# Deformable-convolution bottleneck with group norm, then a power-of-two-weight quantised bottleneck

A Trainium2 kernel in raw Bass, and a series of changes to it. Each change is traced through the code, then its result is given.

The four images are handled as two pairs (`b2`), with the two images of a pair on the two halves of the partitions in the middle layers. TensorE runs every convolution, the group-norm averaging matmuls, the transposes that spread maxima and the idle matmuls that fill its gaps; VectorE and ScalarE share statistics, normalisation, bilinear weights and quantisation, while GpSimd pads, cuts and masks. PSUM is split into three two-bank `slot` tensors and two one-bank `acc` tensors, with `small[b2]` naming the two banks of `slot[2]`. All ordering between engines is explicit: producers raise counting semaphores with `then_inc`, consumers use `wait_ge`, and VectorE orders its own dependent steps with `settle` on the `chain` semaphore.

## The inputs

The reference program's inputs, by name, type and shape:

~~~text
x: float32 [4, 256, 16, 16]
L0_conv_w1: float32 [64, 256, 1, 1]
L0_conv_gn1_scale: float32 [64]
L0_conv_gn1_bias: float32 [64]
L0_conv_w_off: float32 [27, 64, 3, 3]
L0_conv_b_off: float32 [27]
L0_conv_w2: float32 [64, 64, 3, 3]
L0_conv_gn2_scale: float32 [64]
L0_conv_gn2_bias: float32 [64]
L0_conv_w3: float32 [256, 64, 1, 1]
L0_conv_gn3_scale: float32 [256]
L0_conv_gn3_bias: float32 [256]
L1_conv_w1: float32 [64, 256, 1, 1]
L1_conv_peg_w: float32 [64, 1, 3, 3]
L1_conv_peg_b: float32 [64]
L1_conv_w2: float32 [64, 64, 3, 3]
L1_conv_w3: float32 [256, 64, 1, 1]
L1_conv_bn1_g: float32 [64]
L1_conv_bn1_b: float32 [64]
L1_conv_bn1_m: float32 [64]
L1_conv_bn1_v: float32 [64]
L1_conv_bn2_g: float32 [64]
L1_conv_bn2_b: float32 [64]
L1_conv_bn2_m: float32 [64]
L1_conv_bn2_v: float32 [64]
L1_conv_bn3_g: float32 [256]
L1_conv_bn3_b: float32 [256]
L1_conv_bn3_m: float32 [256]
L1_conv_bn3_v: float32 [256]
~~~

## The kernel

This version passes the check below.

~~~python
from contextlib import ExitStack
import concourse.bass as bass
from concourse import mybir
P = 128
B, C, H, W = 4, 256, 16, 16
HALVES = 2
B2 = B // HALVES
N = H * W
CB = 64
TAPS = 9
OFF = 3 * TAPS
OFF_ROWS = 32
CH = C // P
PIX = B2 * N
NQ = N // P
T = B2 * NQ
ROWS_Q = H // NQ
PER_SLOT = 3
TURNS = TAPS // PER_SLOT
TAPS_A = 5
BANK = 512
V_MAIN = BANK // CB
HP, WP = H + 2, W + 2
EPS = 1e-5
QMAX = float(2 ** 15 - 1)
LEAST_MAX = 1e-12
ROUND = 1.5 * 2.0 ** 23
SQRT2 = 1.4142135623730951
LEAST_POWER = 2.0 ** -14
F32 = mybir.dt.float32
BF16 = mybir.dt.bfloat16
I32 = mybir.dt.int32
U8 = mybir.dt.uint8
I8 = mybir.dt.int8
ALU = mybir.AluOpType
ACT = mybir.ActivationFunctionType
AX_X = mybir.AxisListType.X
(V_GN1S, V_GN1B, V_GN2S, V_GN2B, V_GN3S, V_GN3B, V_PEGB, V_BOFF, V_BNG, V_BNB, V_BNM, V_BNV) = (
    0, 1, 2, 3, 4, 8, 12, 13, 14, 18, 22, 26)
V_COLS = 30
Q_W1, Q_PEG, Q_W2, Q_W3 = 0, CH * CB, CH * CB + TAPS, CH * CB + TAPS + TAPS * CB
Q_COLS = Q_W3 + C
C_FOLD, C_COORD, C_ID, C_AVG8, C_DEV8 = 0, CB, CB + H, CB + H + P, CB + H + 2 * P
C_COLS = C_DEV8 + P
PIECES = ((0, 0, 0, 1), (0, 0, 1, 1), (0, 1, 0, 2), (1, 0, 0, 2), (1, 1, 0, 2))
IDLE = (7, 2, 4, 4, 7, 4, 1, 8, 6, 4, 4, 4, 4, 5, 0, 2, 0, 3)
def build(nc, x, first, pairs, consts, woff, grid, w2, w3, wq, out):
    with ExitStack() as ctx:
        def sb(name, shape, dt=F32):
            return ctx.enter_context(nc.sbuf_tensor(name, shape, dt))
        def ps(name, shape):
            return ctx.enter_context(nc.psum_tensor(name, shape, F32))
        def sem(name):
            return ctx.enter_context(nc.semaphore(name))
        x_sb = sb("x_sb", [P, CH, B2, HALVES, N])
        first_sb = sb("first_sb", [P, CH * CB + V_COLS])
        w1_sb = first_sb[:, 0:CH * CB].rearrange("p (c o) -> p c o", c=CH)
        vec = first_sb[:, CH * CB:CH * CB + V_COLS]
        consts_sb = sb("consts_sb", [P, C_COLS])
        pairs_sb = sb("pairs_sb", [P, 2 * P])
        avg2, dev2 = pairs_sb[:, 0:P], pairs_sb[:, P:2 * P]
        ident = consts_sb[:, C_ID:C_ID + P]
        avg8 = consts_sb[:, C_AVG8:C_AVG8 + P]
        dev8 = consts_sb[:, C_DEV8:C_DEV8 + P]
        fold = consts_sb[:, C_FOLD:C_FOLD + CB]
        coord = consts_sb[:, C_COORD:C_COORD + H]
        woff_sb = sb("woff_sb", [P, TAPS, CB])
        grid_sb = sb("grid_sb", [CB, PIX])
        w2_sb = sb("w2_sb", [P, TAPS * CB])
        w3_sb = sb("w3_sb", [P, HALVES, C])
        wq_sb = sb("wq_sb", [P, Q_COLS])
        wq_mag = sb("wq_mag", [P, Q_COLS])
        wq_sign = sb("wq_sign", [P, Q_COLS])
        wqb = sb("wqb", [P, Q_COLS], BF16)
        pegq = sb("pegq", [P, TAPS, CB], BF16)
        feat = sb("feat", [P, B2, HP, WP])
        feat_flat = sb("feat_flat", [P, PIX])
        om_sb = sb("om_sb", [P, PIX])
        omt_sb = sb("omt_sb", [P, B2, NQ, HALVES, OFF_ROWS])
        mask = sb("mask", [P, B2, NQ, HALVES, TAPS])
        hats = sb("hats", [P, T, HALVES, 2, TAPS, H])
        g_rows = [sb(f"g_rows{i}", [P, TAPS, H, W]) for i in range(3)]
        g_cols = [[sb(f"g_cols{b2}{h}", [P, TAPS * NQ, NQ, P]) for h in range(HALVES)] for b2 in range(B2)]
        v_sb = sb("v_sb", [P, B, NQ, TAPS, CB])
        feat2 = sb("feat2", [P, B2, N])
        y0 = sb("y0", [P, CH, B2, HALVES, N])
        act = sb("act", [P, B2, N])
        quot, res = (g_cols[0][h][:].rearrange("p k q n -> p (k q n)")[:, 0:CH * PIX * HALVES].rearrange(
            "p (c b h n) -> p c b h n", c=CH, b=B2, h=HALVES) for h in range(HALVES))
        n1_hi = sb("n1_hi", [P, CH, B2, HALVES, N], BF16)
        n1_lo = sb("n1_lo", [P, CH, B2, HALVES, N], BF16)
        pads = [sb(f"pad{i}", [P, B2, HALVES, HP, WP], BF16) for i in range(2)]
        n4 = sb("n4", [P, B2, HALVES, N], BF16)
        raw = sb("raw", [P, B2, N])
        zeros = sb("zeros", [P, BANK], BF16)
        zero_sb = sb("zero_sb", [P, 1])
        eps_sb = sb("eps_sb", [P, 1])
        stats = sb("stats", [P, B2, 4, 6])
        mv = sb("mv", [P, B2, 4, 2])
        var = sb("var", [P, B2, 4])
        dev_sb = sb("dev_sb", [P, B2, 4])
        std = sb("std", [P, B2, 4])
        rstd = sb("rstd", [P, B2, 4])
        gn_scale = sb("gn_scale", [P, B2, 4])
        mean_gamma = sb("mean_gamma", [P, B2, 4])
        gn_bias = sb("gn_bias", [P, B2, 4])
        bn_std = sb("bn_std", [P, 4])
        bn_inv = sb("bn_inv", [P, 4])
        bn_off = sb("bn_off", [P, 4])
        piece_max = sb("piece_max", [P, B2, 4])
        mx = sb("mx", [P, 5, B2])
        unused = sb("unused", [P, P])
        first_max = sb("first_max", [P, 5])
        first_scale = sb("first_scale", [P, 5])
        q_inv = sb("q_inv", [P, 5])
        q_scale = sb("q_scale", [P, 5])
        q_floor = sb("q_floor", [P, 1])
        bn_minus = sb("bn_minus", [P, 2])
        bn_mul = sb("bn_mul", [P, 4])
        slot = [ps(f"slot{i}", [P, 2 * BANK]) for i in range(3)]
        acc = [ps(f"acc{b2}", [P, BANK]) for b2 in range(B2)]
        small = [slot[2][:, BANK * b2:BANK * b2 + BANK] for b2 in range(B2)]
        first_in, pairs_in, consts_in, woff_in, grid_in, w2_in, w3_in, wq_in, stored = (
            sem(n) for n in ("first_in", "pairs_in", "consts_in", "woff_in", "grid_in", "w2_in", "w3_in", "wq_in", "stored"))
        x_in = [[sem(f"x_in{b2}{c}") for c in range(CH)] for b2 in range(B2)]
        zeros_ready = sem("zeros_ready")
        pads_zero = sem("pads_zero")
        bn_var_ready = sem("bn_var_ready")
        bn_std_ready = sem("bn_std_ready")
        conv1_done = sem("conv1_done")
        mv_ready = sem("mv_ready")
        sums_done = sem("sums_done")
        sq_ready = sem("sq_ready")
        sq_done = sem("sq_done")
        var_ready = sem("var_ready")
        std_ready = sem("std_ready")
        gn_ready = sem("gn_ready")
        means_ready = sem("means_ready")
        feat_ready = sem("feat_ready")
        flat_ready = sem("flat_ready")
        om_done = sem("om_done")
        om_ready = sem("om_ready")
        om_rest_ready = sem("om_rest_ready")
        omt_done = sem("omt_done")
        omt_ready = sem("omt_ready")
        mask_ready = sem("mask_ready")
        diff_ready = sem("diff_ready")
        abs_ready = sem("abs_ready")
        hats_made = sem("hats_made")
        hats_cut = sem("hats_cut")
        hats_ready = sem("hats_ready")
        v_done = sem("v_done")
        v_ready = sem("v_ready")
        g_ready = sem("g_ready")
        turned = sem("turned")
        g_copied = sem("g_copied")
        sampled = sem("sampled")
        feat2_ready = sem("feat2_ready")
        conv3_done = sem("conv3_done")
        norm3_ready = sem("norm3_ready")
        half_read = sem("half_read")
        sign_ready = sem("sign_ready")
        wq_ready = sem("wq_ready")
        placed = sem("placed")
        max_ready = sem("max_ready")
        max_spread = sem("max_spread")
        relu_ready = sem("relu_ready")
        quot_ready = sem("quot_ready")
        lo_ready = sem("lo_ready")
        hi_ready = sem("hi_ready")
        qconv_done = sem("qconv_done")
        bn_mul_ready = sem("bn_mul_ready")
        raw_ready = sem("raw_ready")
        act_ready = sem("act_ready")
        sum_ready = sem("sum_ready")
        half_ready = sem("half_ready")
        res_ready = sem("res_ready")
        chain = sem("dve_chain")
        block = ctx.enter_context(nc.Block())
        def window(tile, b2, k):
            dy, dx = k // 3, k % 3
            return tile[:, b2, dy:dy + H, dx:dx + W]
        def inner(tile, b2):
            return tile[:, b2, 1:1 + H, 1:1 + W]
        def image(t):
            return t.rearrange("p (y x) -> p y x", y=H)
        def rows(h):
            return slice(CB * h, CB * h + CB)
        def flat(t):
            return t.rearrange("p h n -> p (h n)")
        x_v = x.rearrange("(h b) (c p) n -> b c p h n", h=HALVES, c=CH)
        out_v = out.rearrange("(h b) (c p) n -> b c p h n", h=HALVES, c=CH)
        @block.sync
        def _(sp):
            sp.dma_start(first_sb[:], first).then_inc(first_in, 16)
            sp.dma_start(x_sb[:, 1, 0], x_v[0, 1]).then_inc(x_in[0][1], 16)
            sp.dma_start(pairs_sb[:], pairs).then_inc(pairs_in, 16)
            for c in range(CH):
                sp.dma_start(x_sb[:, c, 1], x_v[1, c]).then_inc(x_in[1][c], 16)
            sp.dma_start(woff_sb[:], woff).then_inc(woff_in, 16)
            sp.dma_start(grid_sb[:], grid).then_inc(grid_in, 16)
            sp.dma_start(consts_sb[:], consts).then_inc(consts_in, 16)
            sp.dma_start(w2_sb[:], w2).then_inc(w2_in, 16)
            sp.dma_start(wq_sb[:], wq).then_inc(wq_in, 16)
            sp.dma_start(w3_sb[:], w3).then_inc(w3_in, 16)
            for i, (c, b2, h, n) in enumerate(PIECES):
                sp.wait_ge(res_ready, i + 1)
                if i == len(PIECES) - 1:
                    sp.wait_ge(half_ready, 1)
                sp.dma_start(out_v[b2, c, :, h:h + n], res[:, c, b2, h:h + n]).then_inc(stored, 16)
            sp.wait_ge(stored, 16 * len(PIECES))
        @block.gpsimd
        def _(pool):
            nc.gpsimd.memset(feat[:], 0.0).then_inc(pads_zero, 1)
            for t in pads:
                nc.gpsimd.memset(t[:], 0.0).then_inc(pads_zero, 1)
            for b2 in range(B2):
                pool.wait_ge(feat_ready, b2 + 1)
                nc.gpsimd.tensor_copy(image(feat_flat[:, N * b2:N * b2 + N]), inner(feat, b2)).then_inc(flat_ready, 1)
            for t in range(T):
                if t == 0:
                    pool.wait_ge(hats_made, 1)
                else:
                    pool.wait_ge(abs_ready, t)
                    v = hats[:, t].rearrange("p h a k y -> p (h a k y)")
                    nc.gpsimd.tensor_scalar(v, v, 1.0, 1.0, ALU.min, ALU.subtract).then_inc(hats_cut, 1)
                    pool.wait_ge(hats_cut, t)
                pool.wait_ge(mask_ready, t // NQ + 1)
                nc.gpsimd.tensor_tensor(hats[:, t, :, 1], hats[:, t, :, 1],
                                        mask[:, t // NQ, t % NQ].unsqueeze(3).to_broadcast([P, HALVES, TAPS, H]),
                                        ALU.mult).then_inc(hats_ready, 1)
            pool.wait_ge(wq_ready, 1)
            nc.gpsimd.tensor_tensor(
                pegq[:], fold.unsqueeze(1).to_broadcast([P, TAPS, CB]),
                wqb[:, Q_PEG:Q_PEG + TAPS].unsqueeze(2).to_broadcast([P, TAPS, CB]), ALU.mult).then_inc(placed, 1)
        @block.tensor
        def _(pe):
            def idle(n, bank):
                for _ in range(n):
                    nc.tensor.matmul(bank, zeros[:, 0:P], zeros[:], start=True, stop=True)
            spare = slot[1][:, BANK:2 * BANK]
            pe.wait_ge(zeros_ready, 1)
            idle(IDLE[0], spare)
            def conv1(b2):
                for c in range(CH):
                    pe.wait_ge(x_in[b2][c], 16)
                    for h in range(HALVES):
                        mm = nc.tensor.matmul(acc[b2][rows(h), 0:N], w1_sb[:, c, :], x_sb[:, c, b2, h, :],
                                              start=(c == 0), stop=(c == CH - 1))
                mm.then_inc(conv1_done, 1)
            def pair_sums(n, b2):
                pe.wait_ge(mv_ready, n)
                nc.tensor.matmul(small[b2][:, 0:2], avg2, mv[:, b2, 0, :], start=True, stop=True)
                nc.tensor.matmul(small[b2][:, 4:5], dev2, mv[:, b2, 0, 0:1], start=True, stop=True
                                 ).then_inc(sums_done, 1)
            pe.wait_ge(first_in, 16)
            conv1(0)
            idle(IDLE[1], spare)
            pe.wait_ge(pairs_in, 16)
            pair_sums(1, 0)
            conv1(1)
            idle(IDLE[2], spare)
            def om_step(b2, s):
                for p in range(2):
                    k = s + TAPS_A * p
                    if k < TAPS:
                        mm = nc.tensor.matmul(slot[0][CB * p:CB * p + CB, BANK * b2:BANK * b2 + N],
                                              woff_sb[:, k, :], window(feat, b2, k), start=(s == 0),
                                              stop=(k in (TAPS_A - 1, TAPS - 1)))
                return mm
            def om_turn(b2):
                pe.wait_ge(om_ready, b2 + 1)
                pe.wait_ge(om_rest_ready, b2 + 1)
                for q in range(NQ):
                    at = N * b2 + P * q
                    mm = nc.tensor.matmul(slot[1][:, BANK * b2 + CB * q:BANK * b2 + CB * q + CB],
                                          om_sb[:, at:at + P], fold, start=True, stop=True)
                mm.then_inc(omt_done, 1)
            pe.wait_ge(woff_in, 16)
            for b2 in range(B2):
                pe.wait_ge(feat_ready, b2 + 1)
                for s in range(TAPS_A):
                    mm = om_step(b2, s)
                    if b2 == 0 and s == 0:
                        pair_sums(2, 1)
                    if b2 == 1 and s == 1:
                        pe.wait_ge(consts_in, 16)
                        om_turn(0)
                mm.then_inc(om_done, 1)
            v_banks = [small[0], small[1], acc[0][:], acc[1][:]]
            pe.wait_ge(w2_in, 16)
            def make_v(i):
                b2, q, h = i // 4, i // 2 % 2, i % 2
                pe.wait_ge(flat_ready, b2 + 1)
                if i >= 4:
                    pe.wait_ge(v_ready, i - 3)
                at = N * b2 + P * q
                lhs = feat_flat[rows(h), at:at + P]
                nc.tensor.matmul(v_banks[i % 4], lhs, w2_sb[rows(h), 0:BANK], start=True, stop=True
                                 ).then_inc(v_done, 1)
            def make_last_v(i):
                b2, q, h = i // 4, i // 2 % 2, i % 2
                at = BANK * h + CB * (i // 2)
                return nc.tensor.matmul(slot[0][:, at:at + CB], feat_flat[rows(h), N * b2 + P * q:N * b2 + P * q + P],
                                        w2_sb[rows(h), BANK:TAPS * CB], start=True, stop=True)
            make_v(0)
            make_v(1)
            om_turn(1)
            make_last_v(0)
            make_last_v(1)
            for i in range(2, 2 * T):
                make_v(i)
                mm = make_last_v(i)
            mm.then_inc(v_done, 1)
            slot_of = (1, 2, 0)
            def turn(i):
                pe.wait_ge(g_ready, i + 1)
                for j in range(TURNS):
                    if i == 0:
                        pe.wait_ge(v_ready, (1, 6, 2 * T + 1)[j])
                    else:
                        pe.wait_ge(g_copied, TURNS * (i - 1) + j + 1)
                    for k in range(PER_SLOT * j, PER_SLOT * j + PER_SLOT):
                        for q in range(NQ):
                            at = P * (NQ * (k - PER_SLOT * j) + q)
                            mm = nc.tensor.transpose(slot[slot_of[j]][:, at:at + P],
                                                     g_rows[i % 3][:, k, ROWS_Q * q:ROWS_Q * q + ROWS_Q, :], ident)
                    mm.then_inc(turned, 1)
            def sample(b2, first_tap, last_tap):
                for k in range(first_tap, last_tap + 1):
                    pe.wait_ge(g_copied, TURNS * (4 * b2 + 3) + k // PER_SLOT + 1)
                    for q in range(NQ):
                        for h in range(HALVES):
                            mm = nc.tensor.matmul(
                                acc[b2][rows(h), 0:N], v_sb[:, B2 * h + b2, q, k, :],
                                g_cols[b2][h][:, NQ * k + q].rearrange("p a n -> p (a n)"),
                                start=(k == 0 and q == 0), stop=(k == TAPS - 1 and q == NQ - 1))
                return mm
            for i in range(5):
                turn(i)
            sample(0, 0, 2)
            turn(5)
            sample(0, 3, 5)
            turn(6)
            sample(0, 6, 8).then_inc(sampled, 1)
            turn(7)
            def conv3(b2):
                pe.wait_ge(feat2_ready, b2 + 1)
                for c in range(CH):
                    for h in range(HALVES):
                        mm = nc.tensor.matmul(slot[c][:, BANK * b2 + N * h:BANK * b2 + N * h + N],
                                              w3_sb[:, h, P * c:P * c + P], feat2[:, b2, :],
                                              start=True, stop=True)
                    mm.then_inc(conv3_done, 1)
            def eight_means(b2):
                pe.wait_ge(mv_ready, 4 + 2 * b2)
                nc.tensor.matmul(acc[0][:, 0:4], dev8, mv[:, b2, :, 0], start=True, stop=True)
                nc.tensor.matmul(acc[0][:, 16:20], avg8, mv[:, b2, :, 1], start=True, stop=False,
                                 skip_group_check=True)
                nc.tensor.matmul(small[b2][:, 8:12], avg8, mv[:, b2, :, 0], start=True, stop=True
                                 ).then_inc(sums_done, 1)
            def eight_vars(b2):
                pe.wait_ge(sq_ready, b2 + 1)
                nc.tensor.matmul(acc[0][:, 16:20], avg8, dev_sb[:, b2, :], start=False, stop=True,
                                 skip_group_check=True
                                 ).then_inc(sq_done, 1)
            def spread_max(n, b2):
                pe.wait_ge(max_ready, B2 * (n - 1) + b2 + 1)
                nc.tensor.transpose(small[b2][:, P:2 * P], mx[:, n, b2:b2 + 1].to_broadcast([P, P]), ident
                                    ).then_inc(max_spread, 1)
            sample(1, 0, 0)
            pe.wait_ge(g_copied, TURNS * (2 * T - 1) + 2)
            pair_sums(3, 0)
            sample(1, 1, 3)
            pe.wait_ge(w3_in, 16)
            conv3(0)
            sample(1, 4, 5)
            eight_means(0)
            sample(1, 6, 6)
            eight_vars(0)
            sample(1, 7, 8).then_inc(sampled, 1)
            idle(IDLE[3], spare)
            pair_sums(5, 1)
            idle(IDLE[4], spare)
            conv3(1)
            spread_max(1, 0)
            idle(IDLE[5], acc[1][:])
            eight_means(1)
            idle(IDLE[6], acc[1][:])
            eight_vars(1)
            idle(IDLE[7], acc[1][:])
            spread_max(1, 1)
            idle(IDLE[8], spare)
            for b2 in range(B2):
                for part, ready in ((n1_lo, lo_ready), (n1_hi, hi_ready)):
                    if part is n1_hi or b2 == 1:
                        idle(IDLE[14 + (part is n1_hi) + 2 * b2 - 1], spare)
                    for c in range(CH):
                        pe.wait_ge(ready, CH * b2 + c + 1)
                        for h in range(HALVES):
                            mm = nc.tensor.matmul(acc[b2][rows(h), 0:N], wqb[:, Q_W1 + CB * c:Q_W1 + CB * c + CB],
                                                  part[:, c, b2, h, :], start=(part is n1_lo and c == 0),
                                                  stop=(part is n1_hi and c == CH - 1))
                mm.then_inc(qconv_done, 1)
                if b2 == 1:
                    spread_max(2, 0)
                    idle(IDLE[17], spare)
                    spread_max(2, 1)
            idle(IDLE[9], spare)
            def parts_ready(n, b2):
                pe.wait_ge(lo_ready, CH * B2 + HALVES * (B2 * (n - 2) + b2 + 1))
                pe.wait_ge(hi_ready, CH * B2 + HALVES * (B2 * (n - 2) + b2 + 1))
            def window_conv(weights, pad, n):
                for b2 in range(B2):
                    parts_ready(n, b2)
                    for k in range(TAPS):
                        for h in range(HALVES):
                            mm = nc.tensor.matmul(acc[b2][rows(h), 0:N], weights(k), window(pad[:, b2], h, k),
                                                  start=(k == 0), stop=(k == TAPS - 1))
                    mm.then_inc(qconv_done, 1)
                spread_max(n + 1, 0)
                idle(IDLE[10 + 2 * (n - 2)], spare)
                spread_max(n + 1, 1)
                idle(IDLE[11 + 2 * (n - 2)], spare)
            pe.wait_ge(placed, 1)
            window_conv(lambda k: pegq[:, k, :], pads[0], 2)
            window_conv(lambda k: wqb[:, Q_W2 + CB * k:Q_W2 + CB * k + CB], pads[1], 3)
            for c in range(CH):
                for b2 in range(B2):
                    parts_ready(4, b2)
                    nc.tensor.matmul(slot[c][:, BANK * b2:BANK * b2 + BANK], wqb[:, Q_W3 + P * c:Q_W3 + P * c + P],
                                     flat(n4[:, b2]), start=True, stop=True).then_inc(qconv_done, 1)
        @block.scalar
        def _(a):
            a.dma_start(x_sb[:, 0, 0], x_v[0, 0]).then_inc(x_in[0][0], 16)
            nc.scalar.preload_act_table(ACT.Sqrt)
            a.wait_ge(bn_var_ready, 1)
            nc.scalar.activation(bn_std[:], bn_std[:], ACT.Sqrt).then_inc(bn_std_ready, 1)
            def root(done, b2):
                a.wait_ge(var_ready, done)
                nc.scalar.activation(std[:, b2, 0:1], var[:, b2, 0:1], ACT.Sqrt, bias=eps_sb[:, 0:1]
                                     ).then_inc(std_ready, 1)
            def normalise(done, b2, dst, src, ready):
                a.wait_ge(gn_ready, 2 * done)
                nc.scalar.activation(dst, src, ACT.Relu, bias=gn_bias[:, b2, 0:1], scale=gn_scale[:, b2, 0:1]
                                     ).then_inc(ready, 1)
            root(1, 0)
            a.wait_ge(pads_zero, 1)
            normalise(1, 0, inner(feat, 0), image(acc[0][:, 0:N]), feat_ready)
            root(2, 1)
            normalise(2, 1, inner(feat, 1), image(acc[1][:, 0:N]), feat_ready)
            def copy_om_rest(b2):
                a.wait_ge(om_done, b2 + 1)
                nc.scalar.activation(om_sb[CB:P, N * b2:N * b2 + N], slot[0][CB:P, BANK * b2:BANK * b2 + N],
                                     ACT.Copy).then_inc(om_rest_ready, 1)
            def make_mask(b2):
                a.wait_ge(omt_ready, b2 + 1)
                nc.scalar.activation(mask[:, b2], omt_sb[:, b2, :, :, 2 * TAPS:OFF], ACT.Sigmoid
                                     ).then_inc(mask_ready, 1)
            def copy_omt(b2):
                a.wait_ge(omt_done, b2 + 1)
                nc.scalar.activation(omt_sb[:, b2].rearrange("p q h o -> p (q h o)"),
                                     slot[1][:, BANK * b2:BANK * b2 + NQ * CB], ACT.Copy).then_inc(omt_ready, 1)
                make_mask(b2)
            def distance(t):
                a.wait_ge(diff_ready, t)
                v = hats[:, t].rearrange("p h a k y -> p (h a k y)")
                nc.scalar.activation(v, v, ACT.Abs).then_inc(abs_ready, 1)
            v_banks = [small[0], small[1], acc[0][:], acc[1][:]]
            def copy_v(i):
                b2, q, h = i // 4, i // 2 % 2, i % 2
                a.wait_ge(v_done, i + 1)
                nc.scalar.activation(v_sb[:, B2 * h + b2, q, 0:V_MAIN, :].rearrange("p k o -> p (k o)"),
                                     v_banks[i % 4], ACT.Copy).then_inc(v_ready, 1)
            copy_om_rest(0)
            nc.scalar.preload_act_table(ACT.Sigmoid)
            make_mask(0)
            copy_om_rest(1)
            copy_v(0)
            distance(1)
            copy_v(1)
            copy_omt(1)
            for i in range(2, 2 * T):
                copy_v(i)
                if i in (4, 5):
                    distance(i - 2)
            a.wait_ge(v_done, 2 * T + 1)
            for h in range(HALVES):
                last = nc.scalar.activation(v_sb[:, B2 * h:B2 * h + B2, :, V_MAIN, :],
                                            slot[0][:, BANK * h:BANK * h + T * CB].rearrange(
                                                "p (b q o) -> p b q o", b=B2, q=NQ), ACT.Copy)
            last.then_inc(v_ready, 1)
            def copy_g(i):
                t, h = i // HALVES, i % HALVES
                for j in range(TURNS):
                    a.wait_ge(turned, TURNS * i + j + 1)
                    per = PER_SLOT * NQ
                    nc.scalar.activation(g_cols[t // NQ][h][:, per * j:per * j + per, t % NQ, :],
                                         slot[(1, 2, 0)[j]][:, 0:per * P].rearrange("p (k n) -> p k n", k=per),
                                         ACT.Copy).then_inc(g_copied, 1)
            for i in range(2 * T):
                copy_g(i)
                if i == 4:
                    a.wait_ge(wq_in, 16)
                    nc.scalar.activation(wq_sign[:], wq_sb[:], ACT.Sign).then_inc(sign_ready, 1)
            nc.scalar.preload_act_table(ACT.Sqrt)
            def norm3(b2):
                a.wait_ge(gn_ready, 2 * (4 + 2 * b2))
                for i in (0, 1, 2):
                    c, h = i // HALVES, i % HALVES
                    if c == 1:
                        a.wait_ge(half_read, b2 + 1)
                    nc.scalar.activation(y0[:, c, b2, h, :], slot[c][:, BANK * b2 + N * h:BANK * b2 + N * h + N],
                                         ACT.Identity, bias=gn_bias[:, b2, i:i + 1], scale=gn_scale[:, b2, i:i + 1]
                                         ).then_inc(norm3_ready, 1)
            def relu0(b2):
                a.wait_ge(sum_ready, 4 * b2 + 4)
                nc.scalar.activation(flat(y0[:, 0, b2]), flat(y0[:, 0, b2]), ACT.Relu).then_inc(relu_ready, 1)
            def root4(b2):
                a.wait_ge(sums_done, 4 + 2 * b2)
                nc.scalar.activation(dev_sb[:, b2, :], acc[0][:, 0:4], ACT.Square).then_inc(sq_ready, 1)
                a.wait_ge(sq_done, b2 + 1)
                nc.scalar.activation(std[:, b2, :], acc[0][:, 16:20], ACT.Sqrt, bias=eps_sb[:, 0:1]
                                     ).then_inc(std_ready, 1)
            root(3, 0)
            normalise(3, 0, feat2[:, 0, :], acc[0][:, 0:N], feat2_ready)
            root4(0)
            norm3(0)
            root(4, 1)
            normalise(5, 1, feat2[:, 1, :], acc[1][:, 0:N], feat2_ready)
            relu0(0)
            root4(1)
            norm3(1)
            relu0(1)
            def high_part(dst, src, done):
                a.wait_ge(quot_ready, done)
                nc.scalar.activation(dst, src, ACT.Copy, scale=256.0).then_inc(hi_ready, 1)
            def byte(t, n, dt):
                return t.bitcast(dt).rearrange("p (n e) -> p n e", e=4)[:, :, n]
            for b2 in range(B2):
                for c in range(CH):
                    high_part(flat(n1_hi[:, c, b2]), byte(flat(quot[:, c, b2]), 1, I8), CH * b2 + c + 1)
            q2 = quot[:, 0, 0].rearrange("p b n -> p (b n)")
            def high_parts(n, dst):
                for b2 in range(B2):
                    for h in range(HALVES):
                        src = byte(q2[rows(h), N * b2:N * b2 + N], 1, I8)
                        high_part(dst(b2, h), image(src) if n < 4 else src, CH * B2 + B2 * (n - 2) + b2 + 1)
            a.wait_ge(pads_zero, 3)
            for n in (2, 3):
                high_parts(n, lambda b2, h: inner(pads[n - 2][CB:P, b2], h))
                for b2 in range(B2):
                    a.wait_ge(raw_ready, B2 * (n - 2) + b2 + 1)
                    nc.scalar.activation(act[:, b2, :], raw[:, b2, :], ACT.Relu, bias=bn_off[:, n - 2:n - 1]
                                         ).then_inc(act_ready, 1)
            high_parts(4, lambda b2, h: n4[CB:P, b2, h, :])
            for i, (c, b2, h, n) in enumerate(PIECES):
                a.wait_ge(sum_ready, 4 * B2 + i + 1)
                if i == len(PIECES) - 1:
                    n = 1
                piece = flat(res[:, c, b2, h:h + n])
                nc.scalar.activation(piece, piece, ACT.Relu, bias=bn_off[:, 2 + c:3 + c]).then_inc(res_ready, 1)
        @block.vector
        def _(dve):
            count = [0]
            def settle(ins):
                count[0] += 1
                ins.then_inc(chain, 1)
                dve.wait_ge(chain, count[0])
            tt, ts, stt = nc.vector.tensor_tensor, nc.vector.tensor_scalar, nc.vector.scalar_tensor_tensor
            nc.vector.memset(zeros[:], 0.0).then_inc(zeros_ready, 1)
            nc.vector.memset(eps_sb[:], EPS)
            nc.vector.memset(zero_sb[:], 0.0)
            dve.wait_ge(first_in, 16)
            ts(bn_std[:], vec[:, V_BNV:V_BNV + 4], EPS, None, ALU.add).then_inc(bn_var_ready, 1)
            def moments(b2):
                settle(nc.vector.bn_stats(stats[:, b2, 0, :], acc[b2][:, 0:N]))
                nc.vector.bn_aggr(mv[:, b2, 0, :], stats[:, b2, 0, :]).then_inc(mv_ready, 1)
            def pair_var(done, b2):
                dve.wait_ge(sums_done, done)
                ts(var[:, b2, 0:1], small[b2][:, 4:5], small[b2][:, 4:5], small[b2][:, 1:2], ALU.mult, ALU.add
                   ).then_inc(var_ready, 1)
            def pair_scale(done, b2, gamma, beta):
                settle(tt(mean_gamma[:, b2, 0:1], small[b2][:, 0:1], vec[:, gamma:gamma + 1], ALU.mult))
                dve.wait_ge(std_ready, done)
                settle(nc.vector.reciprocal(rstd[:, b2, 0:1], std[:, b2, 0:1]))
                tt(gn_scale[:, b2, 0:1], rstd[:, b2, 0:1], vec[:, gamma:gamma + 1], ALU.mult).then_inc(gn_ready, 1)
                stt(gn_bias[:, b2, 0:1], mean_gamma[:, b2, 0:1], rstd[:, b2, 0:1], vec[:, beta:beta + 1], ALU.mult,
                    ALU.subtract, reverse1=True).then_inc(gn_ready, 1)
            dve.wait_ge(conv1_done, 1)
            moments(0)
            pair_var(1, 0)
            pair_scale(1, 0, V_GN1S, V_GN1B)
            dve.wait_ge(conv1_done, 2)
            moments(1)
            pair_var(2, 1)
            pair_scale(2, 1, V_GN1S, V_GN1B)
            def add_grid(b2):
                dve.wait_ge(om_done, b2 + 1)
                stt(om_sb[0:CB, N * b2:N * b2 + N], slot[0][0:CB, BANK * b2:BANK * b2 + N],
                    vec[0:CB, V_BOFF:V_BOFF + 1], grid_sb[:, N * b2:N * b2 + N], ALU.add, ALU.add
                    ).then_inc(om_ready, 1)
            def differences(t):
                dve.wait_ge(omt_ready, t // NQ + 1)
                return tt(hats[:, t].rearrange("p h a k y -> p h (a k) y"),
                          omt_sb[:, t // NQ, t % NQ, :, 0:2 * TAPS].unsqueeze(3).to_broadcast(
                              [P, HALVES, 2 * TAPS, H]),
                          coord.unsqueeze(1).unsqueeze(1).to_broadcast([P, HALVES, 2 * TAPS, H]), ALU.subtract)
            def make_hats(t):
                v = hats[:, t].rearrange("p h a k y -> p (h a k y)")
                settle(ts(v.bitcast(I32), v.bitcast(I32), 0x7FFFFFFF, None, ALU.bitwise_and))
                ts(v, v, 1.0, 1.0, ALU.min, ALU.subtract).then_inc(hats_made, 1)
            def make_g(i):
                t, h = i // HALVES, i % HALVES
                dve.wait_ge(hats_ready, t + 1)
                if i >= 3:
                    dve.wait_ge(turned, TURNS * (i - 2))
                tt(g_rows[i % 3][:], hats[:, t, h, 1].unsqueeze(3).to_broadcast([P, TAPS, H, W]),
                   hats[:, t, h, 0].unsqueeze(2).to_broadcast([P, TAPS, H, W]), ALU.mult).then_inc(g_ready, 1)
            dve.wait_ge(grid_in, 16)
            dve.wait_ge(consts_in, 16)
            add_grid(0)
            dve.wait_ge(omt_done, 1)
            nc.vector.tensor_copy(omt_sb[:, 0].rearrange("p q h o -> p (q h o)"), slot[1][:, 0:NQ * CB]
                                  ).then_inc(omt_ready, 1)
            last = differences(0)
            add_grid(1)
            settle(last)
            make_hats(0)
            differences(1).then_inc(diff_ready, 1)
            make_g(0)
            for t in (2, 3):
                differences(t).then_inc(diff_ready, 1)
            for i in range(1, 2 * T):
                make_g(i)
            dve.wait_ge(bn_std_ready, 1)
            settle(nc.vector.reciprocal(bn_std[:], bn_std[:]))
            settle(tt(bn_inv[:], bn_std[:], vec[:, V_BNG:V_BNG + 4], ALU.mult))
            settle(tt(bn_off[:], bn_inv[:], vec[:, V_BNM:V_BNM + 4], ALU.mult))
            settle(tt(bn_off[:], vec[:, V_BNB:V_BNB + 4], bn_off[:], ALU.subtract))
            settle(stt(bn_off[:, 0:1], bn_inv[:, 0:1], vec[:, V_PEGB:V_PEGB + 1], bn_off[:, 0:1], ALU.mult, ALU.add))
            settle(ts(bn_minus[:], bn_off[:, 0:2], -1.0, None, ALU.mult))
            dve.wait_ge(wq_in, 16)
            settle(ts(wq_mag[:].bitcast(I32), wq_sb[:].bitcast(I32), 0x7FFFFFFF, None, ALU.bitwise_and))
            settle(ts(wq_mag[:], wq_mag[:], 1e-20, SQRT2, ALU.add, ALU.mult))
            settle(ts(wq_mag[:].bitcast(I32), wq_mag[:].bitcast(I32), 0x7F800000, None, ALU.bitwise_and))
            settle(ts(wq_mag[:], wq_mag[:], LEAST_POWER, 1.0, ALU.max, ALU.min))
            dve.wait_ge(sign_ready, 1)
            tt(wqb[:], wq_mag[:], wq_sign[:], ALU.mult).then_inc(wq_ready, 1)
            def eight_moments(b2):
                for c in range(CH):
                    dve.wait_ge(conv3_done, CH * b2 + c + 1)
                    for h in range(HALVES):
                        last = nc.vector.bn_stats(stats[:, b2, HALVES * c + h, :],
                                                  slot[c][:, BANK * b2 + N * h:BANK * b2 + N * h + N])
                    settle(last)
                    for i in range(HALVES * c, HALVES * c + HALVES):
                        last = nc.vector.bn_aggr(mv[:, b2, i, :], stats[:, b2, i, :])
                last.then_inc(mv_ready, 1)
            def eight_scale(b2):
                dve.wait_ge(sums_done, 4 + 2 * b2)
                tt(mean_gamma[:, b2, :], small[b2][:, 8:12], vec[:, V_GN3S:V_GN3S + CH * HALVES], ALU.mult
                   ).then_inc(means_ready, 1)
                dve.wait_ge(std_ready, 4 + 2 * b2)
                settle(nc.vector.reciprocal(rstd[:, b2, :], std[:, b2, :]))
                tt(gn_scale[:, b2, :], rstd[:, b2, :], vec[:, V_GN3S:V_GN3S + CH * HALVES], ALU.mult
                   ).then_inc(gn_ready, 1)
                dve.wait_ge(means_ready, b2 + 1)
                settle(tt(dev_sb[:, b2, :], rstd[:, b2, :], mean_gamma[:, b2, :], ALU.mult))
                tt(gn_bias[:, b2, :], vec[:, V_GN3B:V_GN3B + CH * HALVES], dev_sb[:, b2, :], ALU.subtract
                   ).then_inc(gn_ready, 1)
            def norm3(b2):
                dve.wait_ge(gn_ready, 2 * (4 + 2 * b2))
                ts(y0[:, 1, b2, 1, :], slot[1][:, BANK * b2 + N:BANK * b2 + 2 * N], gn_scale[:, b2, 3:4],
                   gn_bias[:, b2, 3:4], ALU.mult, ALU.add).then_inc(half_read, 1)
            def residual(b2):
                for i, normed in ((3, 0), (0, 1), (1, 2), (2, 3)):
                    c, h = i // HALVES, i % HALVES
                    if normed:
                        dve.wait_ge(norm3_ready, 3 * b2 + normed)
                    else:
                        dve.wait_ge(half_read, b2 + 1)
                    last = nc.vector.tensor_tensor_reduce(y0[:, c, b2, h, :], y0[:, c, b2, h, :], x_sb[:, c, b2, h, :],
                                                          1.0, 0.0, ALU.add, ALU.max, piece_max[:, b2, i:i + 1])
                    last.then_inc(sum_ready, 1)
                dve.wait_ge(sum_ready, 4 * b2 + 4)
                nc.vector.tensor_reduce(mx[:, 1, b2:b2 + 1], piece_max[:, b2, :], AX_X, ALU.max
                                        ).then_inc(max_ready, 1)
                return ts(flat(y0[:, 1, b2]), flat(y0[:, 1, b2]), 0.0, None, ALU.max)
            def first_half_max(n, floor):
                dve.wait_ge(max_spread, B2 * (n - 1) + 1)
                settle(nc.vector.tensor_reduce(first_max[:, n:n + 1], small[0][:, P:2 * P], AX_X, ALU.max))
                settle(ts(first_scale[:, n:n + 1], first_max[:, n:n + 1], floor, 1.0 / QMAX, ALU.max, ALU.mult))
            def make_scale(n):
                dve.wait_ge(max_spread, B2 * (n - 1) + 2)
                settle(nc.vector.tensor_tensor_reduce(unused[:], small[1][:, P:2 * P],
                                                      zero_sb[:].to_broadcast([P, P]), 1.0 / QMAX,
                                                      first_scale[:, n:n + 1], ALU.add, ALU.max,
                                                      q_scale[:, n:n + 1]))
                settle(nc.vector.reciprocal(q_inv[:, n:n + 1], q_scale[:, n:n + 1]))
            dve.wait_ge(sampled, 1)
            moments(0)
            pair_var(3, 0)
            pair_scale(3, 0, V_GN2S, V_GN2B)
            eight_moments(0)
            eight_scale(0)
            norm3(0)
            dve.wait_ge(sampled, 2)
            moments(1)
            pair_var(5, 1)
            pair_scale(5, 1, V_GN2S, V_GN2B)
            residual(0)
            eight_moments(1)
            first_half_max(1, LEAST_MAX)
            eight_scale(1)
            norm3(1)
            last = residual(1)
            settle(last)
            make_scale(1)
            def quotient(n, dst, src):
                ts(dst, src, q_inv[:, n:n + 1], ROUND, ALU.mult, ALU.add).then_inc(quot_ready, 1)
            def byte(t, n, dt):
                return t.bitcast(dt).rearrange("p (n e) -> p n e", e=4)[:, :, n]
            def low_part(dst, src, done):
                dve.wait_ge(quot_ready, done)
                nc.vector.tensor_copy(dst, src).then_inc(lo_ready, 1)
            def low1(i):
                b2, c = i // CH, i % CH
                low_part(flat(n1_lo[:, c, b2]), byte(flat(quot[:, c, b2]), 0, U8), i + 1)
            for i in range(B2 * CH):
                b2, c = i // CH, i % CH
                if c == 0:
                    dve.wait_ge(relu_ready, b2 + 1)
                quotient(1, flat(quot[:, c, b2]), flat(y0[:, c, b2]))
                if i > 0:
                    low1(i - 1)
            low1(B2 * CH - 1)
            q2 = quot[:, 0, 0].rearrange("p b n -> p (b n)")
            def parts(n, srcs, dst):
                done = CH * B2 + HALVES * B2 * (n - 2)
                dve.wait_ge(hi_ready, done)
                dve.wait_ge(lo_ready, done)
                for b2 in range(B2):
                    at = N * b2
                    if n > 2:
                        dve.wait_ge(act_ready, B2 * (n - 3) + b2 + 1)
                    quotient(n, q2[:, at:at + N], srcs[b2])
                    if n == 4 and b2 == 0:
                        settle(ts(bn_mul[:, 2:4], bn_inv[:, 2:4], q_scale[:, 4:5], None, ALU.mult))
                    for h in range(HALVES):
                        low = byte(q2[rows(h), at:at + N], 0, U8)
                        low_part(dst(b2, h), image(low) if n < 4 else low, CH * B2 + B2 * (n - 2) + b2 + 1)
            for b2 in range(B2):
                dve.wait_ge(qconv_done, b2 + 1)
                nc.vector.tensor_reduce(mx[:, 2, b2:b2 + 1], acc[b2][:, 0:N], AX_X, ALU.max,
                                        apply_absolute_value=True).then_inc(max_ready, 1)
                if b2 == 0:
                    settle(ts(q_floor[:], q_inv[:, 1:2], LEAST_MAX, None, ALU.mult))
            first_half_max(2, q_floor[:, 0:1])
            make_scale(2)
            parts(2, [acc[b2][:, 0:N] for b2 in range(B2)], lambda b2, h: inner(pads[0][0:CB, b2], h))
            settle(tt(q_scale[:, 2:3], q_scale[:, 2:3], q_scale[:, 1:2], ALU.mult))
            settle(tt(bn_mul[:, 0:1], q_scale[:, 2:3], bn_inv[:, 0:1], ALU.mult))
            for n in (3, 4):
                for b2 in range(B2):
                    dve.wait_ge(qconv_done, B2 * (n - 2) + b2 + 1)
                    if n == 4:
                        dve.wait_ge(act_ready, b2 + 1)
                    top = mx[:, n, b2:b2 + 1]
                    nc.vector.tensor_tensor_reduce(raw[:, b2, :], acc[b2][:, 0:N],
                                                   bn_mul[:, n - 3:n - 2].to_broadcast([P, N]), 1.0,
                                                   bn_minus[:, n - 3:n - 2], ALU.mult, ALU.max, top
                                                   ).then_inc(raw_ready, 1)
                    dve.wait_ge(raw_ready, B2 * (n - 3) + b2 + 1)
                    ts(top, top, bn_off[:, n - 3:n - 2], None, ALU.add).then_inc(max_ready, 1)
                first_half_max(n, LEAST_MAX)
                make_scale(n)
                parts(n, [act[:, b2, :] for b2 in range(B2)],
                      (lambda b2, h: inner(pads[1][0:CB, b2], h)) if n == 3 else (lambda b2, h: n4[0:CB, b2, h, :]))
                if n == 3:
                    settle(tt(bn_mul[:, 1:2], q_scale[:, 3:4], bn_inv[:, 1:2], ALU.mult))
            for i, (c, b2, h, n) in enumerate(PIECES):
                dve.wait_ge(qconv_done, 3 * B2 + B2 * c + b2 + 1)
                at = BANK * b2 + N * h
                stt(flat(res[:, c, b2, h:h + n]), slot[c][:, at:at + N * n], bn_mul[:, 2 + c:3 + c],
                    flat(y0[:, c, b2, h:h + n]), ALU.mult, ALU.add).then_inc(sum_ready, 1)
            dve.wait_ge(sum_ready, 4 * B2 + len(PIECES))
            ts(res[:, c, b2, 1, :], res[:, c, b2, 1, :], bn_off[:, 2 + c:3 + c], 0.0, ALU.add, ALU.max
               ).then_inc(half_ready, 1)
def kernel(**inputs):
    import numpy as np
    import concourse.bacc as bacc
    from concourse.bass_utils import run_bass_kernel_spmd as run
    f = np.float32
    a = {k: np.asarray(v) for k, v in inputs.items()}
    first = np.zeros((P, CH * CB + V_COLS), f)
    first[:, 0:CH * CB] = a["L0_conv_w1"][:, :, 0, 0].reshape(CB, CH, P).transpose(2, 1, 0).reshape(P, CH * CB)
    vec = first[:, CH * CB:]
    def both(col, v):
        vec[:CB, col] = v
        vec[CB:, col] = v
    for col, name in ((V_GN1S, "L0_conv_gn1_scale"), (V_GN1B, "L0_conv_gn1_bias"), (V_GN2S, "L0_conv_gn2_scale"),
                      (V_GN2B, "L0_conv_gn2_bias"), (V_PEGB, "L1_conv_peg_b")):
        both(col, a[name])
    for col, name in ((V_GN3S, "L0_conv_gn3_scale"), (V_GN3B, "L0_conv_gn3_bias")):
        vec[:, col:col + CH * HALVES] = np.repeat(a[name].reshape(CH, P).T, HALVES, axis=1)
    for h in range(HALVES):
        vec[OFF_ROWS * h:OFF_ROWS * h + OFF, V_BOFF] = a["L0_conv_b_off"]
    for col, p in ((V_BNG, "g"), (V_BNB, "b"), (V_BNM, "m"), (V_BNV, "v")):
        both(col, a["L1_conv_bn1_" + p])
        both(col + 1, a["L1_conv_bn2_" + p])
        vec[:, col + 2:col + 4] = a["L1_conv_bn3_" + p].reshape(CH, P).T
    consts = np.zeros((P, C_COLS), f)
    eye = np.eye(P, dtype=f)
    consts[:, C_ID:C_ID + P] = eye
    pairs = np.zeros((P, 2 * P), f)
    for g, t, at_avg, at_dev in ((2, pairs, 0, P), (8, consts, C_AVG8, C_DEV8)):
        mean = np.kron(np.eye(P // g, dtype=f), np.full((g, g), 1.0 / g, f))
        t[:, at_avg:at_avg + P] = mean
        t[:, at_dev:at_dev + P] = eye - mean
    for p in range(2):
        consts[CB * p:CB * p + CB, C_FOLD:C_FOLD + CB] = eye[0:CB, 0:CB]
    consts[:, C_COORD:C_COORD + H] = np.arange(H, dtype=f)
    woff = np.zeros((HALVES, CB, TAPS, HALVES, OFF_ROWS), f)
    for h in range(HALVES):
        woff[h, :, :, h, 0:OFF] = a["L0_conv_w_off"].reshape(OFF, CB, TAPS).transpose(1, 2, 0)
    grid = np.zeros((HALVES, OFF_ROWS, B2, H, W), f)
    for k in range(TAPS):
        grid[:, k] = np.arange(W, dtype=f) + (k % 3 - 1)
        grid[:, TAPS + k] = (np.arange(H, dtype=f) + (k // 3 - 1))[:, None]
    w2 = np.zeros((HALVES, CB, TAPS * CB), f)
    w2[:] = a["L0_conv_w2"].reshape(CB, CB, TAPS).transpose(1, 2, 0).reshape(CB, TAPS * CB)
    w3 = np.zeros((HALVES, CB, HALVES, C), f)
    for h in range(HALVES):
        w3[h, :, h] = a["L0_conv_w3"][:, :, 0, 0].T
    wq = np.zeros((HALVES, CB, Q_COLS), f)
    wq.reshape(P, Q_COLS)[:, Q_W1:Q_W1 + CH * CB] = a["L1_conv_w1"][:, :, 0, 0].reshape(CB, CH, P).transpose(
        2, 1, 0).reshape(P, CH * CB)
    wq[:, :, Q_PEG:Q_PEG + TAPS] = a["L1_conv_peg_w"].reshape(CB, TAPS)
    wq[:, :, Q_W2:Q_W2 + TAPS * CB] = a["L1_conv_w2"].reshape(CB, CB, TAPS).transpose(1, 2, 0).reshape(CB, TAPS * CB)
    wq[:, :, Q_W3:Q_W3 + C] = a["L1_conv_w3"][:, :, 0, 0].T
    arrays = {
        "x": np.ascontiguousarray(a["x"]).reshape(B, C, N), "first": first, "pairs": pairs, "consts": consts,
        "woff": woff.reshape(P, TAPS, CB), "grid": grid.reshape(CB, PIX), "w2": w2.reshape(P, TAPS * CB),
        "w3": w3.reshape(P, HALVES, C), "wq": wq.reshape(P, Q_COLS),
    }
    nc = bacc.Bacc("TRN2", target_bir_lowering=False, num_devices=1)
    args = [nc.dram_tensor(k, v.shape, F32, kind="ExternalInput").ap() for k, v in arrays.items()]
    out = nc.dram_tensor("out", (B, C, N), F32, kind="ExternalOutput").ap()
    build(nc, *args, out)
    r = run(nc, [arrays], core_ids=[0])
    return r.results[0]["out"].reshape(B, C, H, W)
~~~

## The check

Each version is built for the chip and then run in the instruction-level simulator with its race detector on. The run must end, and the outputs must be finite and agree with the reference within bounds. A version can fail by a data race (a PSUM bank conflict among them), a semaphore race, a deadlock, NaN or inf, wrong values, a read of memory that it has not written, or a refusal by the build. The simulator fills memory that was never written with NaN and refuses most reads of bytes that still belong to an earlier tile.

## Change 1, to the kernel above

~~~diff
--- before.py
+++ after.py
@@ -43,7 +43,7 @@
 C_FOLD, C_COORD, C_ID, C_AVG8, C_DEV8 = 0, CB, CB + H, CB + H + P, CB + H + 2 * P
 C_COLS = C_DEV8 + P
 PIECES = ((0, 0, 0, 1), (0, 0, 1, 1), (0, 1, 0, 2), (1, 0, 0, 2), (1, 1, 0, 2))
-IDLE = (7, 2, 4, 4, 7, 4, 1, 8, 6, 4, 4, 4, 4, 5, 0, 2, 0, 3)
+IDLE = (7, 2, 4, 4, 5, 3, 0, 5, 6, 5, 4, 4, 2, 4, 1, 1, 1, 1)
 def build(nc, x, first, pairs, consts, woff, grid, w2, w3, wq, out):
     with ExitStack() as ctx:
         def sb(name, shape, dt=F32):
@@ -354,15 +354,12 @@
                     mm.then_inc(conv3_done, 1)
             def eight_means(b2):
                 pe.wait_ge(mv_ready, 4 + 2 * b2)
-                nc.tensor.matmul(acc[0][:, 0:4], dev8, mv[:, b2, :, 0], start=True, stop=True)
-                nc.tensor.matmul(acc[0][:, 16:20], avg8, mv[:, b2, :, 1], start=True, stop=False,
-                                 skip_group_check=True)
-                nc.tensor.matmul(small[b2][:, 8:12], avg8, mv[:, b2, :, 0], start=True, stop=True
+                nc.tensor.matmul(small[b2][:, 8:12], avg8, mv[:, b2, :, 0], start=True, stop=True)
+                nc.tensor.matmul(small[b2][:, 12:16], dev8, mv[:, b2, :, 0], start=True, stop=True
                                  ).then_inc(sums_done, 1)
             def eight_vars(b2):
                 pe.wait_ge(sq_ready, b2 + 1)
-                nc.tensor.matmul(acc[0][:, 16:20], avg8, dev_sb[:, b2, :], start=False, stop=True,
-                                 skip_group_check=True
+                nc.tensor.matmul(small[b2][:, 16:20], avg8, var[:, b2, :], start=True, stop=True
                                  ).then_inc(sq_done, 1)
             def spread_max(n, b2):
                 pe.wait_ge(max_ready, B2 * (n - 1) + b2 + 1)
@@ -384,11 +381,11 @@
             idle(IDLE[4], spare)
             conv3(1)
             spread_max(1, 0)
-            idle(IDLE[5], acc[1][:])
+            idle(IDLE[5], acc[0][:])
             eight_means(1)
-            idle(IDLE[6], acc[1][:])
+            idle(IDLE[6], acc[0][:])
             eight_vars(1)
-            idle(IDLE[7], acc[1][:])
+            idle(IDLE[7], acc[0][:])
             spread_max(1, 1)
             idle(IDLE[8], spare)
             for b2 in range(B2):
@@ -517,10 +514,8 @@
                 a.wait_ge(sum_ready, 4 * b2 + 4)
                 nc.scalar.activation(flat(y0[:, 0, b2]), flat(y0[:, 0, b2]), ACT.Relu).then_inc(relu_ready, 1)
             def root4(b2):
-                a.wait_ge(sums_done, 4 + 2 * b2)
-                nc.scalar.activation(dev_sb[:, b2, :], acc[0][:, 0:4], ACT.Square).then_inc(sq_ready, 1)
                 a.wait_ge(sq_done, b2 + 1)
-                nc.scalar.activation(std[:, b2, :], acc[0][:, 16:20], ACT.Sqrt, bias=eps_sb[:, 0:1]
+                nc.scalar.activation(std[:, b2, :], small[b2][:, 16:20], ACT.Sqrt, bias=eps_sb[:, 0:1]
                                      ).then_inc(std_ready, 1)
             root(3, 0)
             normalise(3, 0, feat2[:, 0, :], acc[0][:, 0:N], feat2_ready)
@@ -653,14 +648,19 @@
                     for h in range(HALVES):
                         last = nc.vector.bn_stats(stats[:, b2, HALVES * c + h, :],
                                                   slot[c][:, BANK * b2 + N * h:BANK * b2 + N * h + N])
-                    settle(last)
-                    for i in range(HALVES * c, HALVES * c + HALVES):
-                        last = nc.vector.bn_aggr(mv[:, b2, i, :], stats[:, b2, i, :])
+                settle(last)
+                for i in range(CH * HALVES):
+                    last = nc.vector.bn_aggr(mv[:, b2, i, :], stats[:, b2, i, :])
                 last.then_inc(mv_ready, 1)
-            def eight_scale(b2):
+            def eight_squares(b2):
                 dve.wait_ge(sums_done, 4 + 2 * b2)
+                last = nc.vector.tensor_copy(dev_sb[:, b2, :], small[b2][:, 12:16])
                 tt(mean_gamma[:, b2, :], small[b2][:, 8:12], vec[:, V_GN3S:V_GN3S + CH * HALVES], ALU.mult
                    ).then_inc(means_ready, 1)
+                settle(last)
+                settle(tt(dev_sb[:, b2, :], dev_sb[:, b2, :], dev_sb[:, b2, :], ALU.mult))
+                tt(var[:, b2, :], dev_sb[:, b2, :], mv[:, b2, :, 1], ALU.add).then_inc(sq_ready, 1)
+            def eight_scale(b2):
                 dve.wait_ge(std_ready, 4 + 2 * b2)
                 settle(nc.vector.reciprocal(rstd[:, b2, :], std[:, b2, :]))
                 tt(gn_scale[:, b2, :], rstd[:, b2, :], vec[:, V_GN3S:V_GN3S + CH * HALVES], ALU.mult
@@ -703,6 +703,7 @@
             pair_var(3, 0)
             pair_scale(3, 0, V_GN2S, V_GN2B)
             eight_moments(0)
+            eight_squares(0)
             eight_scale(0)
             norm3(0)
             dve.wait_ge(sampled, 2)
@@ -712,6 +713,7 @@
             residual(0)
             eight_moments(1)
             first_half_max(1, LEAST_MAX)
+            eight_squares(1)
             eight_scale(1)
             norm3(1)
             last = residual(1)
~~~

This moves the squaring of the eight-channel deviations from ScalarE to VectorE in a new `eight_squares`, sends their matmuls to `small[b2]`, reduces `var` in one matmul, and retargets and retunes idle matmuls. Two things are to be checked: whether VectorE has finished reading `small[b2]` before `eight_vars` writes that bank, and whether the single `settle` in `eight_moments` covers all four `bn_stats` results.

For `b2 = 0`, `eight_means` raises `sums_done` to 4, and VectorE then reads `small[0]` twice: the `tensor_copy` of columns 12:16 and the `tt` on columns 8:12. `settle(last)` waits for the copy, the square is settled after it, and the `tt` into `var` raises `sq_ready`. VectorE's queue is strict FIFO, so that increment follows both reads. `eight_vars` waits for `sq_ready` at 1, and at 2 for `b2 = 1`, before writing columns 16:20.

`eight_moments` issues four `bn_stats`, and `last` is the fourth. The Trainium skill, "VectorE: DVE Perf Modes", says a dependent VectorE read can be stale, and that a semaphore or one intervening operation removes this. The first three `bn_stats` stand ahead of the fourth in VectorE's queue, so the `chain` wait on the fourth covers all four results. All four `bn_aggr` read finished statistics.

The idle runs now in `acc[0]` stand behind `conv3(0)`, which waits for `feat2_ready` at 1, raised by ScalarE's read of `acc[0]`.

Verdict: it passes the check.

Result: the version passed the check.

## Change 2, to the kernel above

~~~diff
--- before.py
+++ after.py
@@ -43,7 +43,7 @@
 C_FOLD, C_COORD, C_ID, C_AVG8, C_DEV8 = 0, CB, CB + H, CB + H + P, CB + H + 2 * P
 C_COLS = C_DEV8 + P
 PIECES = ((0, 0, 0, 1), (0, 0, 1, 1), (0, 1, 0, 2), (1, 0, 0, 2), (1, 1, 0, 2))
-IDLE = (7, 2, 4, 4, 7, 4, 1, 8, 6, 4, 4, 4, 4, 5, 0, 2, 0, 3)
+IDLE = (7, 2, 3, 2, 3, 1, 0, 6, 6, 2, 1, 2, 0, 7, 0, 0, 0, 0)
 def build(nc, x, first, pairs, consts, woff, grid, w2, w3, wq, out):
     with ExitStack() as ctx:
         def sb(name, shape, dt=F32):
@@ -354,9 +354,9 @@
                     mm.then_inc(conv3_done, 1)
             def eight_means(b2):
                 pe.wait_ge(mv_ready, 4 + 2 * b2)
-                nc.tensor.matmul(acc[0][:, 0:4], dev8, mv[:, b2, :, 0], start=True, stop=True)
                 nc.tensor.matmul(acc[0][:, 16:20], avg8, mv[:, b2, :, 1], start=True, stop=False,
                                  skip_group_check=True)
+                nc.tensor.matmul(acc[0][:, 0:4], dev8, mv[:, b2, :, 0], start=True, stop=True)
                 nc.tensor.matmul(small[b2][:, 8:12], avg8, mv[:, b2, :, 0], start=True, stop=True
                                  ).then_inc(sums_done, 1)
             def eight_vars(b2):
~~~

This issues the `avg8` matmul that opens the sum in `acc[0][:, 16:20]` before the `dev8` matmul instead of after it, and retunes the `IDLE` counts. Two things are to be checked: whether the written-bits of `acc[0][:, 16:20]` are still set when `eight_vars` adds to it, and whether every reuse of `spare` and `acc[1]` is ordered by semaphores whatever the `IDLE` counts.

`eight_means` now writes `acc[0]` in this order: `avg8` into columns 16:20 with `start=True, stop=False`, then `dev8` into columns 0:4 with `start=True`. Both outputs cover 128 partitions of one 2 KiB bank. The Trainium skill, "PSUM — Partial Sum Buffer", says a starting matmul clears the written-bits of the whole bank over the quadrants it writes, whichever columns it names, and leaves the data. The `dev8` matmul therefore clears the bits that `avg8` had just set on 16:20.

`eight_vars` then issues its matmul on 16:20 with `start=False`. It finds the bits clear and overwrites, so the mean of the per-channel variances is lost and only the averaged squared deviations remain.

The reuse of banks holds: `conv3(1)` waits for `feat2_ready` at 2 before any idle run into `acc[1]`, and `spread_max(1, 1)` waits for `max_ready` at 2 before `idle(IDLE[8], spare)`. The loss is in the sum: `std` is too small, `gn_scale` too large, and `norm3` writes wrong values.

Verdict: it gives wrong values.

Result: the version gave wrong values.

~~~text
output 0 (4, 256, 16, 16): relative error 3.641e-01 (under 2e-2 is asked for); farthest at (1, 91, 12, 10): 16.417030334472656 for 9.338065147399902
~~~

## Change 3, to the kernel above

~~~diff
--- before.py
+++ after.py
@@ -43,7 +43,7 @@
 C_FOLD, C_COORD, C_ID, C_AVG8, C_DEV8 = 0, CB, CB + H, CB + H + P, CB + H + 2 * P
 C_COLS = C_DEV8 + P
 PIECES = ((0, 0, 0, 1), (0, 0, 1, 1), (0, 1, 0, 2), (1, 0, 0, 2), (1, 1, 0, 2))
-IDLE = (7, 2, 4, 4, 7, 4, 1, 8, 6, 4, 4, 4, 4, 5, 0, 2, 0, 3)
+IDLE = (7, 2, 3, 2, 3, 1, 0, 6, 6, 2, 1, 2, 0, 7, 0, 0, 0, 0)
 def build(nc, x, first, pairs, consts, woff, grid, w2, w3, wq, out):
     with ExitStack() as ctx:
         def sb(name, shape, dt=F32):
@@ -355,14 +355,12 @@
             def eight_means(b2):
                 pe.wait_ge(mv_ready, 4 + 2 * b2)
                 nc.tensor.matmul(acc[0][:, 0:4], dev8, mv[:, b2, :, 0], start=True, stop=True)
-                nc.tensor.matmul(acc[0][:, 16:20], avg8, mv[:, b2, :, 1], start=True, stop=False,
-                                 skip_group_check=True)
                 nc.tensor.matmul(small[b2][:, 8:12], avg8, mv[:, b2, :, 0], start=True, stop=True
                                  ).then_inc(sums_done, 1)
             def eight_vars(b2):
+                nc.tensor.matmul(acc[0][:, 16:20], avg8, mv[:, b2, :, 1], start=True, stop=False)
                 pe.wait_ge(sq_ready, b2 + 1)
-                nc.tensor.matmul(acc[0][:, 16:20], avg8, dev_sb[:, b2, :], start=False, stop=True,
-                                 skip_group_check=True
+                nc.tensor.matmul(acc[0][:, 16:20], avg8, dev_sb[:, b2, :], start=False, stop=True
                                  ).then_inc(sq_done, 1)
             def spread_max(n, b2):
                 pe.wait_ge(max_ready, B2 * (n - 1) + b2 + 1)
~~~

This moves the `avg8` matmul over `mv` from `eight_means` to the head of `eight_vars`, drops both `skip_group_check` flags and retunes the `IDLE` counts. Two things are to be checked: whether both `acc[0][:, 16:20]` matmuls form one unbroken accumulation group, and whether ScalarE's `Square` read of `acc[0][:, 0:4]` is ordered against the moved matmul's write to that bank.

Both matmuls on `acc[0][:, 16:20]` now stand in `eight_vars`: the first with `start=True, stop=False`, the second with `start=False, stop=True`. Between them is only `pe.wait_ge(sq_ready, b2 + 1)`, so the bits set by the first are still set for the second. The group is unbroken, and its opening clears bits, not the data in columns 0:4.

In `eight_means(0)` the last matmul raises `sums_done` to 4. This releases ScalarE's `Square`, which reads `acc[0][:, 0:4]` and then raises `sq_ready`. TensorE continues with `sample(1, 6, 6)`, four matmuls into `acc[1]` gated by `g_copied` at 24, a count that ScalarE raised in `copy_g(7)`, ahead of the `Square` in its queue. It then issues the `avg8` matmul into `acc[0]`, one line before the wait on `sq_ready`.

No wait separates that write from the `Square`. Both use 128 partitions of one bank, and the Trainium skill, "PSUM — Partial Sum Buffer", counts such a pair as a collision even on disjoint columns. The race stands.

Verdict: it fails with a data race.

Result: the version failed with a data race.

~~~text
PsumBankConflict: PSUM bank conflict (core 0): Activation READ(acc0) and the earlier PE WRITE(acc0) both use PSUM bank 6, partitions 0-31, and nothing orders them: the earlier instruction is PE instruction #279 and engine Activation is only synchronized with PE instructions through #274. Two engines may not access one 2048-byte PSUM bank within the same 32-partition quadrant at the same time, reads included and whether or not their bytes overlap (here partitions 0-127 on PE and 0-127 on Activation): the bank is one single-ported RAM per partition and the hardware does not arbitrate. On trn2 the NEFF runs to completion and NRT reports TRAINIUM_NC_ERROR_TYPE_PSUM_COLLISION (NRT_EXEC_COMPLETED_WITH_ERR, code 1004), a colliding read can return corrupted data and a colliding Activation or DVE write is mostly dropped; measured for every pairing of a PE write, an Activation read or write and a DVE read or write in one block, clean across quadrants and across banks. Order the two with a semaphore wait, or put them on different banks. (neuron-cc's scheduler fences such pairs, in a pass concourse does not run; Tile serializes the accesses to each PSUM bank.)
[cut]
~~~

## Change 4, on top of change 1

~~~diff
--- before.py
+++ after.py
@@ -241,7 +241,8 @@
             spare = slot[1][:, BANK:2 * BANK]
             pe.wait_ge(zeros_ready, 1)
             idle(IDLE[0], spare)
-            def conv1(b2):
+            pe.wait_ge(first_in, 16)
+            for b2 in range(B2):
                 for c in range(CH):
                     pe.wait_ge(x_in[b2][c], 16)
                     for h in range(HALVES):
@@ -253,13 +254,10 @@
                 nc.tensor.matmul(small[b2][:, 0:2], avg2, mv[:, b2, 0, :], start=True, stop=True)
                 nc.tensor.matmul(small[b2][:, 4:5], dev2, mv[:, b2, 0, 0:1], start=True, stop=True
                                  ).then_inc(sums_done, 1)
-            pe.wait_ge(first_in, 16)
-            conv1(0)
-            idle(IDLE[1], spare)
             pe.wait_ge(pairs_in, 16)
             pair_sums(1, 0)
-            conv1(1)
-            idle(IDLE[2], spare)
+            idle(IDLE[1], spare)
+            pair_sums(2, 1)
             def om_step(b2, s):
                 for p in range(2):
                     k = s + TAPS_A * p
@@ -281,9 +279,7 @@
                 pe.wait_ge(feat_ready, b2 + 1)
                 for s in range(TAPS_A):
                     mm = om_step(b2, s)
-                    if b2 == 0 and s == 0:
-                        pair_sums(2, 1)
-                    if b2 == 1 and s == 1:
+                    if b2 == 1 and s == 2:
                         pe.wait_ge(consts_in, 16)
                         om_turn(0)
                 mm.then_inc(om_done, 1)
@@ -390,8 +386,6 @@
             idle(IDLE[8], spare)
             for b2 in range(B2):
                 for part, ready in ((n1_lo, lo_ready), (n1_hi, hi_ready)):
-                    if part is n1_hi or b2 == 1:
-                        idle(IDLE[14 + (part is n1_hi) + 2 * b2 - 1], spare)
                     for c in range(CH):
                         pe.wait_ge(ready, CH * b2 + c + 1)
                         for h in range(HALVES):
@@ -401,7 +395,6 @@
                 mm.then_inc(qconv_done, 1)
                 if b2 == 1:
                     spread_max(2, 0)
-                    idle(IDLE[17], spare)
                     spread_max(2, 1)
             idle(IDLE[9], spare)
             def parts_ready(n, b2):
~~~

This runs both first convolutions back to back, places `pair_sums(2, 1)` before the offset convolution, delays `om_turn(0)` by one step and removes several idle runs. Two things are to be checked: whether `mv_ready` can reach 2 without any TensorE work queued behind `pair_sums(2, 1)`, and whether `om_turn(0)` at step 2 leaves the open sums in `slot[0]` intact and its waits satisfiable.

`pair_sums(2, 1)` waits for `mv_ready` at 2, raised by `moments(1)`. Before that VectorE waits for `conv1_done` at 1, `sums_done` at 1, `std_ready` at 1 and `conv1_done` at 2. TensorE's loop raises `conv1_done` to 2 and `pair_sums(1, 0)` raises `sums_done` to 1, both ahead in its queue. `std_ready` comes from `root(1, 0)`, released by `var_ready` from `pair_var(1, 0)`. The chain needs nothing queued behind.

At `b2 == 1` the open sums lie in `slot[0][:, 512:768]`, the second bank of that slot. `om_turn(0)` writes `slot[1][:, 0:128]`, so its `start=True` clears bits in a different bank. Its waits need `consts_in`, `om_ready` at 1 and `om_rest_ready` at 1. The last two need `om_done` at 1, raised after the `b2 == 0` steps; VectorE reaches `add_grid(0)` and ScalarE `copy_om_rest(0)` once `sums_done` is 2, `pads_zero` has reached 1 and the input loads land.

The matmuls in `idle` carry no `then_inc`, so removing runs alters no count. Every wait is met.

Verdict: it passes the check.

Result: the version passed the check.

## Change 5, to the kernel above

~~~diff
--- before.py
+++ after.py
@@ -43,7 +43,7 @@
 C_FOLD, C_COORD, C_ID, C_AVG8, C_DEV8 = 0, CB, CB + H, CB + H + P, CB + H + 2 * P
 C_COLS = C_DEV8 + P
 PIECES = ((0, 0, 0, 1), (0, 0, 1, 1), (0, 1, 0, 2), (1, 0, 0, 2), (1, 1, 0, 2))
-IDLE = (7, 2, 4, 4, 7, 4, 1, 8, 6, 4, 4, 4, 4, 5, 0, 2, 0, 3)
+IDLE = (7, 2, 4, 5, 7, 3, 2, 8, 5, 2, 5, 5, 5, 7, 1, 1, 1, 1)
 def build(nc, x, first, pairs, consts, woff, grid, w2, w3, wq, out):
     with ExitStack() as ctx:
         def sb(name, shape, dt=F32):
~~~

This alters only the `IDLE` tuple, lengthening some runs of filler matmuls, shortening others and giving a run to positions that had none. Two things are to be checked: whether both `norm3(1)` readers of `slot[1]`'s second bank have finished before `idle(IDLE[8], spare)` and the later runs overwrite it, and whether `normalise(5, 1, ...)` has read `acc[1]` before the idle runs there.

`conv3(1)` puts its `c = 1` result in the second bank of `slot[1]`, which is `spare`. ScalarE's `norm3(1)` reads columns 512:768 at `i = 2`, raising `norm3_ready` to 6; VectorE's reads 768:1024, raising `half_read` to 2. `residual(1)` waits for both counts before its `tensor_reduce` raises `max_ready` to 2. `spread_max(1, 1)` waits for that 2 and stands ahead of `idle(IDLE[8], spare)` and the later runs.

`acc[1]` is read by `moments(1)`, which raises `mv_ready` to 5, and by `normalise(5, 1, feat2[:, 1, :], acc[1][:, 0:N], feat2_ready)`, which raises `feat2_ready` to 2. `pair_sums(5, 1)` waits for the first and `conv3(1)` for the second, and both precede `idle(IDLE[5], acc[1][:])`.

`IDLE[6]`, now 2, falls inside the open sum in `acc[0][:, 16:20]` but writes `acc[1]`. `IDLE[14]` and `IDLE[16]`, now 1, fall between the low and high parts of the sums in `acc[0]` and `acc[1]` but write `spare`. A starting matmul clears bits only in its own bank, so all these sums survive.

Verdict: it passes the check.

Result: the version passed the check.
